# Moving the per-field projection to batch-major PSUM output, sharing the outer products between VectorE and ScalarE, and re-splitting one shared product round

A Trainium2 kernel in raw Bass, reviewed for correctness before it was run.

## The reference

~~~python
import numpy as np
import jax
import jax.numpy as jnp
def _softmax(x, axis=-1):
    return jax.nn.softmax(x, axis=axis)
def _gelu(x):
    return jax.nn.gelu(x, approximate=True)
def _silu(x):
    return jax.nn.silu(x)
def _sigmoid(x):
    return jax.nn.sigmoid(x)
def _layernorm(x, axis=-1, eps=1e-05):
    m = jnp.mean(x, axis=axis, keepdims=True)
    v = jnp.var(x, axis=axis, keepdims=True)
    return (x - m) / jnp.sqrt(v + eps)
def _scatter_add(tgt, idx, src, axis=0):
    return tgt.at[idx].add(src)
def _segment_sum(src, seg, n):
    return jax.ops.segment_sum(src, seg, n)
kernel_name = 'mk_dlrm_tower_d1_rec_r8_805dca'
def setup_inputs(seed: int=0):
    np.random.seed(seed)
    _w = jnp.asarray
    def _rec_inputs():
        import jax
        import jax.numpy as jnp
        _tk = jax.random.key(seed)
        dense_ctx = jax.random.normal(jax.random.fold_in(_tk, 190), (2048, 16), jnp.float32)
        ids = jnp.stack([jax.random.randint(jax.random.fold_in(_tk, 200 + f), (2048,), 0, v, jnp.int32) for f, v in enumerate([1000, 1000, 1250, 12500, 1000, 1250, 1250, 1000, 1000, 12500, 1000, 1000, 12500, 12500, 12500, 1000])], axis=1)
        tbl_0 = 0.05 * jax.random.normal(jax.random.fold_in(_tk, 500 + 0), (1000, 256), jnp.float32)
        tbl_1 = 0.05 * jax.random.normal(jax.random.fold_in(_tk, 500 + 1), (1000, 256), jnp.float32)
        tbl_2 = 0.05 * jax.random.normal(jax.random.fold_in(_tk, 500 + 2), (1250, 256), jnp.float32)
        tbl_3 = 0.05 * jax.random.normal(jax.random.fold_in(_tk, 500 + 3), (12500, 256), jnp.float32)
        tbl_4 = 0.05 * jax.random.normal(jax.random.fold_in(_tk, 500 + 4), (1000, 256), jnp.float32)
        tbl_5 = 0.05 * jax.random.normal(jax.random.fold_in(_tk, 500 + 5), (1250, 256), jnp.float32)
        tbl_6 = 0.05 * jax.random.normal(jax.random.fold_in(_tk, 500 + 6), (1250, 256), jnp.float32)
        tbl_7 = 0.05 * jax.random.normal(jax.random.fold_in(_tk, 500 + 7), (1000, 256), jnp.float32)
        tbl_8 = 0.05 * jax.random.normal(jax.random.fold_in(_tk, 500 + 8), (1000, 256), jnp.float32)
        tbl_9 = 0.05 * jax.random.normal(jax.random.fold_in(_tk, 500 + 9), (12500, 256), jnp.float32)
        tbl_10 = 0.05 * jax.random.normal(jax.random.fold_in(_tk, 500 + 10), (1000, 256), jnp.float32)
        tbl_11 = 0.05 * jax.random.normal(jax.random.fold_in(_tk, 500 + 11), (1000, 256), jnp.float32)
        tbl_12 = 0.05 * jax.random.normal(jax.random.fold_in(_tk, 500 + 12), (12500, 256), jnp.float32)
        tbl_13 = 0.05 * jax.random.normal(jax.random.fold_in(_tk, 500 + 13), (12500, 256), jnp.float32)
        tbl_14 = 0.05 * jax.random.normal(jax.random.fold_in(_tk, 500 + 14), (12500, 256), jnp.float32)
        tbl_15 = 0.05 * jax.random.normal(jax.random.fold_in(_tk, 500 + 15), (1000, 256), jnp.float32)
        _rk = jax.random.fold_in(_tk, 7)
        W_top1 = 0.125 * jax.random.normal(jax.random.fold_in(_tk, 801), (64, 512), jnp.float32)
        W_top2 = 0.0441942 * jax.random.normal(jax.random.fold_in(_tk, 802), (512, 256), jnp.float32)
        W_top3 = 0.0625 * jax.random.normal(jax.random.fold_in(_tk, 803), (256, 1), jnp.float32)
        b_top1 = jnp.zeros((512,), jnp.float32)
        b_top2 = jnp.zeros((256,), jnp.float32)
        return (dense_ctx, ids, tbl_0, tbl_1, tbl_2, tbl_3, tbl_4, tbl_5, tbl_6, tbl_7, tbl_8, tbl_9, tbl_10, tbl_11, tbl_12, tbl_13, tbl_14, tbl_15, W_top1, b_top1, W_top2, b_top2, W_top3)
    dense_ctx, ids, tbl_0, tbl_1, tbl_2, tbl_3, tbl_4, tbl_5, tbl_6, tbl_7, tbl_8, tbl_9, tbl_10, tbl_11, tbl_12, tbl_13, tbl_14, tbl_15, W_top1, b_top1, W_top2, b_top2, W_top3 = _rec_inputs()
    def _L0_rec_setup():
        import jax, jax.numpy as jnp
        import numpy as np
        B, F, E = (512, 16, 256)
        N_LAYERS = 3
        key = jax.random.key(seed)
        k1, k2, k3 = jax.random.split(key, 3)
        x = jax.random.normal(k1, (B, F, E), dtype=jnp.float32)
        Ws = jax.random.normal(k2, (N_LAYERS, F, F * F), dtype=jnp.float32) * 0.05
        bs = jax.random.normal(k3, (N_LAYERS, F), dtype=jnp.float32) * 0.05
        return {'x': x, 'Ws': Ws, 'bs': bs}
    _L0_rec_all = _L0_rec_setup()
    _L0_rec_in = {k: v for k, v in _L0_rec_all.items() if k in ('Ws', 'bs')}
    del _L0_rec_all
    return {'dense_ctx': dense_ctx, 'ids': ids, 'tbl_0': tbl_0, 'tbl_1': tbl_1, 'tbl_2': tbl_2, 'tbl_3': tbl_3, 'tbl_4': tbl_4, 'tbl_5': tbl_5, 'tbl_6': tbl_6, 'tbl_7': tbl_7, 'tbl_8': tbl_8, 'tbl_9': tbl_9, 'tbl_10': tbl_10, 'tbl_11': tbl_11, 'tbl_12': tbl_12, 'tbl_13': tbl_13, 'tbl_14': tbl_14, 'tbl_15': tbl_15, 'W_top1': W_top1, 'b_top1': b_top1, 'W_top2': W_top2, 'b_top2': b_top2, 'W_top3': W_top3, 'L0_rec_Ws': _L0_rec_in['Ws'], 'L0_rec_bs': _L0_rec_in['bs']}
def reference(dense_ctx, ids, tbl_0, tbl_1, tbl_2, tbl_3, tbl_4, tbl_5, tbl_6, tbl_7, tbl_8, tbl_9, tbl_10, tbl_11, tbl_12, tbl_13, tbl_14, tbl_15, W_top1, b_top1, W_top2, b_top2, W_top3, L0_rec_Ws, L0_rec_bs):
    import jax
    import jax.numpy as jnp
    def _L0_rec_ref(x, Ws, bs):
        import jax, jax.numpy as jnp
        import numpy as np
        B, F, E = (512, 16, 256)
        N_LAYERS = 3
        B_, F_, E_ = x.shape
        n_layers = Ws.shape[0]
        xk = x
        outs = []
        for i in range(n_layers):
            z = jnp.einsum('bfe,bge->bfge', x, xk).reshape(B_, F_ * F_, E_)
            z = jnp.swapaxes(z, 1, 2)
            z = jnp.einsum('bcl,oc->bol', z, Ws[i]) + bs[i][None, :, None]
            z = jax.nn.relu(z)
            z = jnp.sum(z, axis=-1)
            outs.append(z)
            xk = jnp.broadcast_to(z[:, :, None], (B_, F_, E_))
        return jnp.concatenate(outs, axis=1)
    e = jnp.stack([tbl_0[ids[:, 0]], tbl_1[ids[:, 1]], tbl_2[ids[:, 2]], tbl_3[ids[:, 3]], tbl_4[ids[:, 4]], tbl_5[ids[:, 5]], tbl_6[ids[:, 6]], tbl_7[ids[:, 7]], tbl_8[ids[:, 8]], tbl_9[ids[:, 9]], tbl_10[ids[:, 10]], tbl_11[ids[:, 11]], tbl_12[ids[:, 12]], tbl_13[ids[:, 13]], tbl_14[ids[:, 14]], tbl_15[ids[:, 15]]], axis=1)
    z = _L0_rec_ref(e, L0_rec_Ws, L0_rec_bs)
    z = z.reshape(z.shape[0], -1)
    h = jnp.concatenate([z, dense_ctx], axis=1)
    h = jnp.maximum(h @ W_top1 + b_top1, 0.0)
    h = jnp.maximum(h @ W_top2 + b_top2, 0.0)
    y = h @ W_top3
    return y
_drawn_inputs = setup_inputs
def setup_inputs(seed=0):
    import zlib
    import numpy as np
    out = dict(_drawn_inputs(seed))
    spreads = {'b_top1': (0.0, 2.0), 'b_top2': (0.0, 2.0)}
    factors = {'dense_ctx': 8.0}
    for name, (base, spread) in spreads.items():
        noise = np.random.default_rng([zlib.crc32(name.encode()), seed]).standard_normal(out[name].shape)
        drawn = base * np.exp(spread * noise) if base else spread * noise
        out[name] = jnp.asarray(drawn.astype(out[name].dtype))
    for name, factor in factors.items():
        out[name] = (out[name] * factor).astype(out[name].dtype)
    return out
~~~

## The kernel before

This version passed the check below.

~~~python
import concourse.bass as bass
from concourse import mybir
from contextlib import ExitStack
B, F, E, L, O = 2048, 16, 256, 3, 16
DENSE, H1, H2 = 16, 512, 256
P = 128
NB = B // P
NC = E // P
COLS = F * P
BANK = 512
FPB = BANK // P
NJ = COLS // BANK
TILE = P // NJ
FF = F * F
ROUNDS = [("dve", 1), ("act", 0), ("dve", 2), ("dve", 3), ("pool", 7), ("dve", 4), ("pool", 8), ("dve", 5),
          ("dve", 6)]
NR = len(ROUNDS)
DVE_ROUNDS = [r for r, (who, _) in enumerate(ROUNDS) if who == "dve"]
POOL_ROUNDS = [r for r, (who, _) in enumerate(ROUNDS) if who == "pool"]
SHARED = len(DVE_ROUNDS) - 1
DVE_RING = 3
BANKS = 3
NG = COLS * NC // BANK
HIN = L * O + DENSE
NQ = 4
FIRST_LOOP, LOOP_END, PERIODS = 2, (NB - 1) // 2, NB // 2
LAST = NB - 1
PLAN = dict(vector=(0, 1, "zsum", 2, "layer 2", 3, "layer 1", 4, 5),
            evacuations=(0, 0, 2, 2, 2, 2, 0, 0, 0),
            squares=(0, 0, 0, 0, 0, 0, 1, 1, 2),
            layer2=(0, 0, 0, 5, 5, 4, 2, 0, 0),
            layer1=(0, 0, 0, 0, 0, 0, 2, 4, 4),
            late=(3, 3, 0, 0, 0, 0, 0, 0, 0),
            ut=3)
LAST_PLAN = dict(vector=(0, 1, "zsum", 2, "layer 1", 3, "layer 2", 4, 5),
                 evacuations=(0,) * NR, squares=(0,) * NR,
                 layer2=(0, 0, 0, 0, 0, 0, 6, 5, 5),
                 layer1=(0, 0, 0, 4, 6, 6, 0, 0, 0),
                 late=PLAN["late"],
                 ut=6)
CHUNKS = (4, 4, 4, 2, 2)
NJOBS = 8
TOP_JOBS = {LAST - 1: (1, 1, 0, 0, 0, 0, 2, 1, 0), LAST: (0, 0, 0, 1, 1, 2, 1, 1, 1)}
EARLY_JOBS = 2
SCALAR_O = (8, 8)
POOL_O = 3
DRAIN = (("top", 1), ("old", 4), ("top", 1), ("old", 3), ("top", 1), ("layer 1", 8), ("top", 2), ("old", 3),
         ("top", 1), ("old", 3), ("top", 1), ("old", 3), ("top", 1), ("layer 2", 8))
def tower(nc, tables, ids, dense, w0, wu, bias0, bias12, identity, pick, w_top1, w_top2, w_top3, b_top1,
          b_top2, out):
    f32, i32, u32 = mybir.dt.float32, mybir.dt.int32, mybir.dt.uint32
    ALU = mybir.AluOpType
    ACT = mybir.ActivationFunctionType
    AX = mybir.AxisListType
    ds = bass.ds
    ctx = ExitStack()
    with ctx:
        def sb(name, shape, dt=f32):
            return ctx.enter_context(nc.sbuf_tensor(name, shape, dt))
        def sem(name):
            return ctx.enter_context(nc.semaphore(name))
        gathered = sb("gathered", [P, 2, F, E])
        xt = sb("xt", [P, 2, NC, COLS])
        squares = sb("squares", [P, NC, COLS])
        dve_prods = sb("dve_prods", [P, DVE_RING, NC, COLS])
        pool_prods = sb("pool_prods", [P, NC, COLS + COLS // 2])
        relus = sb("relus", [P, BANKS, BANK])
        u_sb = sb("u_sb", [P, BANK])
        ut_sb = sb("ut_sb", [P, 2, BANK])
        outer = sb("outer", [P, 2, O * FF])
        zsum = sb("zsum", [P, P])
        z0 = sb("z0", [P, 2, O])
        z1 = sb("z1", [P, 2, O])
        z2 = sb("z2", [P, 2, O])
        h_all = sb("h_all", [P, NB, HIN])
        idx_all = sb("idx_all", [P, NB * F], i32)
        idx = sb("idx", [P, 2, F], i32)
        w0_sb = sb("w0_sb", [P, NC, TILE])
        wu_sb = sb("wu_sb", [P, NC, TILE])
        bias0_sb = sb("bias0_sb", [P, 1])
        bias0x2 = sb("bias0x2", [P, 1])
        bias12_sb = sb("bias12_sb", [P, 2 * O])
        ident = sb("ident", [P, P])
        pick_sb = sb("pick_sb", [P, TILE])
        h2 = sb("h2", [P, 2, BANK])
        y = u_sb[0:1, :]
        wt3 = sb("wt3", [P, 2])
        bt1 = sb("bt1", [P, 4])
        bt2 = sb("bt2", [P, 2])
        zero = sb("zero", [P, 1])
        wt1 = gathered[:, 0, 0:2, :].rearrange("p a b -> p (a b)")
        wt2 = gathered[:, 0, 2:6, :].rearrange("p k n -> p (k n)")
        h_in = gathered[:, 0, 6:8, :].rearrange("p a b -> p (a b)")
        h1 = gathered[:, 0, 8:16, :].rearrange("p (m a) b -> p m (a b)", m=4)
        old_outer = squares[:].rearrange("p c n -> p (c n)")
        ps = [ctx.enter_context(nc.psum_tensor(f"ps{i}", [P, BANK], f32)) for i in range(8)]
        ps_round, ps_tr, ps_sum, ps_u = ps[0:BANKS], ps[3:5], ps[5:7], ps[7]
        idx_loaded = sem("idx_loaded")
        idx_ready = sem("idx_ready")
        idx_copied = sem("idx_copied")
        rows_loaded = [sem("rows_loaded0"), sem("rows_loaded1")]
        first_rows_loaded = [sem(f"first_rows_loaded{i}") for i in range(NJ)]
        consts_loaded = sem("consts_loaded")
        bias_ready = sem("bias_ready")
        tr_done = sem("tr_done")
        xt_ready = sem("xt_ready")
        squares_ready = sem("squares_ready")
        dve_prods_ready = sem("dve_prods_ready")
        pool_prods_ready = sem("pool_prods_ready")
        round_done = sem("round_done")
        relu_ready = sem("relu_ready")
        sum_done = sem("sum_done")
        zsum_ready = sem("zsum_ready")
        zt_done = sem("zt_done")
        z0_ready = sem("z0_ready")
        u_done = sem("u_done")
        u_copied = sem("u_copied")
        ut_done = sem("ut_done")
        ut_ready = sem("ut_ready")
        outer_ready = [sem("outer1_ready"), sem("outer2_ready")]
        layer_done = [sem("layer1_done"), sem("layer2_done")]
        old_outer_ready = sem("old_outer_ready")
        pool_outer_ready = sem("pool_outer_ready")
        vector_layer_done = sem("vector_layer_done")
        kept = sem("kept")
        dense_loaded = sem("dense_loaded")
        top_zeroed = sem("top_zeroed")
        top_loaded = sem("top_loaded")
        top_done = sem("top_done")
        top_ready = sem("top_ready")
        stored = sem("stored")
        block = ctx.enter_context(nc.Block())
        NCONST, NTOP = 7, 5
        def periods(eng, step):
            for k in range(FIRST_LOOP):
                for s in range(2):
                    step(k, s)
            with eng.Fori(FIRST_LOOP, LOOP_END) as k:
                for s in range(2):
                    step(k, s)
            for k in range(LOOP_END, PERIODS):
                for s in range(2):
                    step(k, s)
        def plan(k, s):
            return LAST_PLAN if isinstance(k, int) and 2 * k + s == LAST else PLAN
        def top_jobs(k, s, r):
            if not isinstance(k, int) or 2 * k + s not in TOP_JOBS:
                return []
            t = 2 * k + s
            start = sum(TOP_JOBS[LAST - 1]) * (t == LAST) + sum(TOP_JOBS[t][:r])
            return [divmod(i, NJOBS) for i in range(start, start + TOP_JOBS[t][r])]
        first_drain_job = sum(map(sum, TOP_JOBS.values()))
        def outer_view(l, o, n):
            return outer[:, l, FF * o:FF * (o + n)].rearrange("p (o f g) -> p o f g", o=n, f=F)
        def u_view(r, l, o, n):
            u = ut_sb[:, r, :].rearrange("p (f m) -> p m f", m=TILE)[:, O * l + o:O * l + o + n, :]
            return u.unsqueeze(3).to_broadcast([P, n, F, F])
        def z_view(z, r, n):
            return z[:, r, :].unsqueeze(1).unsqueeze(1).to_broadcast([P, n, F, F])
        def has(k, s, lag):
            return not isinstance(k, int) or 0 <= 2 * k + s - lag < NB
        def wait(eng, semaphore, value):
            if not isinstance(value, int) or value > 0:
                eng.wait_ge(semaphore, value)
        def slot(table, r):
            return range(sum(table[:r]), sum(table[:r + 1]))
        def halves(d):
            if d == F // 2:
                return [(0, d * P, 0, d * P)]
            return [(0, d * P, 0, (F - d) * P), ((F - d) * P, 0, (F - d) * P, d * P)]
        @block.gpsimd
        def _(pool):
            pool.wait_ge(idx_loaded, 16)
            def gather(k, r):
                b = 2 * k + r
                if not (isinstance(k, int) and k == 0):
                    used = NG * (b - 1)
                    pool.wait_ge(tr_done, used)
                nc.gpsimd.tensor_copy(idx[:, r, :], idx_all[:, ds(F * b, F)]).then_inc(idx_copied, 1)
                copied = b + 1
                if not isinstance(k, int):
                    copied = pool.to_reg(copied)
                pool.wait_ge(idx_loaded, 16)
                pool.wait_ge(idx_copied, copied)
                first = isinstance(k, int) and k == 0 and r == 0
                for f in range(F):
                    pool.indirect_dma_start(
                        out=gathered[:, r, f, :], out_offset=None, in_=tables[f],
                        in_offset=bass.IndirectOffsetOnAxis(ap=idx[:, r, f:f + 1].bitcast(u32), axis=0),
                    ).then_inc(first_rows_loaded[f // FPB] if first else rows_loaded[r], 16)
            def products(k, s):
                t = 2 * k + s
                pool.wait_ge(xt_ready, NG * (t + 1))
                for i, r in enumerate(POOL_ROUNDS):
                    wait(pool, round_done, NR * (t - 1) + r + 1)
                    for c in range(NC):
                        for a, b, o, n in halves(ROUNDS[r][1]):
                            last = nc.gpsimd.tensor_tensor(pool_prods[:, c, COLS * i + o:COLS * i + o + n],
                                                           xt[:, s, c, a:a + n], xt[:, s, c, b:b + n], ALU.mult)
                    last.then_inc(pool_prods_ready, 1)
                pool.wait_ge(round_done, NR * t + DVE_ROUNDS[SHARED - DVE_RING] + 1)
                for a, b, o, n in halves(ROUNDS[DVE_ROUNDS[SHARED]][1]):
                    last = nc.gpsimd.tensor_tensor(dve_prods[:, SHARED % DVE_RING, 1, o:o + n],
                                                   xt[:, s, 1, a:a + n], xt[:, s, 1, b:b + n], ALU.mult)
                last.then_inc(pool_prods_ready, 1)
            def step(k, s):
                if has(k, s, 0):
                    products(k, s)
                if has(k, s, -2):
                    gather(k + 1, s)
            gather(0, 0)
            gather(0, 1)
            periods(pool, step)
            r = (LAST - 1) % 2
            pool.wait_ge(round_done, NR * LAST + ROUNDS.index(("act", 0)) + 1)
            pool.wait_ge(ut_ready, LAST)
            pool.wait_ge(layer_done[0], LAST)
            nc.gpsimd.tensor_tensor(old_outer.rearrange("p (o f g) -> p o f g", o=O, f=F), u_view(r, 1, 0, O),
                                    z_view(z1, r, O), ALU.mult).then_inc(old_outer_ready, 1)
            r = LAST % 2
            pool.wait_ge(ut_ready, NB)
            for l in range(2):
                pool.wait_ge(layer_done[l], NB - 1 - l)
                pool.wait_ge((z0_ready, layer_done[0])[l], NB)
                if l:
                    pool.wait_ge(vector_layer_done, 1)
                nc.gpsimd.tensor_tensor(outer_view(l, O - POOL_O, POOL_O), u_view(r, l, O - POOL_O, POOL_O),
                                        z_view((z0, z1)[l], r, POOL_O), ALU.mult).then_inc(pool_outer_ready, 1)
        @block.sync
        def _(sp):
            sp.dma_start(idx_all[:], ids).then_inc(idx_loaded, 16)
            for dst, src in ((ident[:], identity), (w0_sb[:], w0), (wu_sb[:], wu), (bias0_sb[:], bias0),
                             (bias12_sb[:], bias12), (pick_sb[:], pick)):
                sp.dma_start(dst, src).then_inc(consts_loaded, 16)
            sp.dma_start(h_all[:, :, L * O:L * O + DENSE], dense).then_inc(consts_loaded, 16)
            sp.wait_ge(top_zeroed, 1)
            for dst, src in ((wt1[0:HIN, :], w_top1), (wt2, w_top2), (wt3[:], w_top3),
                             (bt1[:], b_top1), (bt2[:], b_top2)):
                sp.dma_start(dst, src).then_inc(top_loaded, 16)
            for n, size in enumerate(CHUNKS):
                start = P * sum(CHUNKS[:n])
                sp.wait_ge(top_ready, NJOBS * (n + 1))
                sp.dma_start(out[:, start:start + P * size], y[:, 0:P * size]).then_inc(stored, 16)
            sp.wait_ge(stored, 16 * len(CHUNKS))
        @block.vector
        def _(dve):
            nc.vector.memset(zero[:], 0.0)
            dve.wait_ge(consts_loaded, 16 * NCONST)
            nc.vector.tensor_tensor(bias0x2[:], bias0_sb[:], bias0_sb[:], ALU.add).then_inc(bias_ready, 1)
            def products(k, s, i):
                t, n_dve = 2 * k + s, len(DVE_ROUNDS)
                if i == 0:
                    dve.wait_ge(xt_ready, NG * (t + 1))
                if i >= DVE_RING:
                    dve.wait_ge(round_done, NR * t + DVE_ROUNDS[i - DVE_RING] + 1)
                else:
                    wait(dve, round_done, NR * (t - 1) + DVE_ROUNDS[i - DVE_RING] + 1)
                for c in range(1 if i == SHARED else NC):
                    for a, b, o, n in halves(ROUNDS[DVE_ROUNDS[i]][1]):
                        last = nc.vector.tensor_tensor(dve_prods[:, i % DVE_RING, c, o:o + n],
                                                       xt[:, s, c, a:a + n], xt[:, s, c, b:b + n], ALU.mult)
                last.then_inc(dve_prods_ready, 1)
            def outer_product(k, s, l):
                t = 2 * k + s
                r = (s - 1 - l) % 2
                z = (z0, z1)[l]
                dve.wait_ge((z0_ready, layer_done[0])[l], t - l)
                dve.wait_ge(ut_ready, t - l)
                wait(dve, layer_done[l], t - 1 - l)
                nc.vector.tensor_tensor(outer_view(l, 0, O), u_view(r, l, 0, O), z_view(z, r, O),
                                        ALU.mult).then_inc(outer_ready[l], 1)
            def keep(k, s, l):
                t = 2 * k + s
                lag = (1, 2, 2)[l]
                if l == 2:
                    dve.wait_ge(layer_done[1], t - 1)
                done = nc.vector.tensor_copy(h_all[:, ds(t - lag, 1), O * l:O * (l + 1)],
                                             (z0, z1, z2)[l][:, (s - lag) % 2, :].unsqueeze(1))
                if l == 2:
                    done.then_inc(kept, 1)
            def step(k, s):
                t = 2 * k + s
                if isinstance(k, int) and t == LAST - 1:
                    dve.wait_ge(tr_done, NG * LAST)
                    nc.vector.memset(h_in, 0.0)
                    nc.vector.memset(wt1, 0.0).then_inc(top_zeroed, 1)
                for part in plan(k, s)["vector"]:
                    if part == "zsum":
                        if has(k, s, 1):
                            dve.wait_ge(sum_done, NR * t)
                            nc.vector.tensor_copy(zsum[:], ps_sum[(s - 1) % 2][:, 0:P]).then_inc(zsum_ready, 1)
                    elif part == "layer 2":
                        if has(k, s, 2):
                            outer_product(k, s, 1)
                            keep(k, s, 1)
                    elif part == "layer 1":
                        if has(k, s, 1):
                            dve.wait_ge(zt_done, t)
                            nc.vector.tensor_copy(z0[:, (s - 1) % 2, :],
                                                  ps_sum[(s - 1) % 2][:, P:P + O]).then_inc(z0_ready, 1)
                            outer_product(k, s, 0)
                            keep(k, s, 0)
                    elif has(k, s, 0):
                        products(k, s, part)
                if has(k, s, 2):
                    keep(k, s, 2)
            periods(dve, step)
            dve.wait_ge(sum_done, NR * NB)
            nc.vector.tensor_copy(zsum[:], ps_sum[LAST % 2][:, 0:P]).then_inc(zsum_ready, 1)
            dve.wait_ge(zt_done, NB)
            nc.vector.tensor_copy(z0[:, LAST % 2, :], ps_sum[LAST % 2][:, P:P + O]).then_inc(z0_ready, 1)
            dve.wait_ge(ut_ready, NB)
            for l in range(2):
                z, z_out = (z0, z1, z2)[l:l + 2]
                dve.wait_ge((z0_ready, layer_done[0])[l], NB)
                if l:
                    dve.wait_ge(vector_layer_done, 1)
                dve.wait_ge(layer_done[l], NB - 1 - l)
                for o, n in ((0, SCALAR_O[l]), (SCALAR_O[l], O - POOL_O - SCALAR_O[l])):
                    nc.vector.tensor_tensor(outer_view(l, o, n), u_view(LAST % 2, l, o, n),
                                            z_view(z, LAST % 2, n), ALU.mult).then_inc(outer_ready[l], 1)
                dve.wait_ge(outer_ready[l], NB + 1 - l)
                for o in range(SCALAR_O[l], O):
                    if o == O - POOL_O:
                        dve.wait_ge(pool_outer_ready, l + 1)
                    pre = outer[:, l, FF * o:FF * (o + 1)]
                    done = nc.vector.scalar_tensor_tensor(
                        out=pre, in0=pre, scalar=bias12_sb[:, O * l + o:O * l + o + 1],
                        in1=zero[:, 0:1].to_broadcast([P, FF]), op0=ALU.add, op1=ALU.max,
                        accum_out=z_out[:, LAST % 2, o:o + 1])
                done.then_inc(vector_layer_done, 1)
            for b, l in ((LAST, 0), (LAST - 1, 1), (LAST - 1, 2), (LAST, 1), (LAST, 2)):
                if l == 2:
                    dve.wait_ge(layer_done[1], b + 1)
                    if b == LAST:
                        dve.wait_ge(vector_layer_done, 2)
                done = nc.vector.tensor_copy(h_all[:, b:b + 1, O * l:O * (l + 1)],
                                             (z0, z1, z2)[l][:, b % 2, :].unsqueeze(1))
                if l == 2:
                    done.then_inc(kept, 1)
        @block.scalar
        def _(act):
            act.wait_ge(bias_ready, 1)
            def evacuate(k, r, g):
                b = 2 * k + r
                if g == 0:
                    wait(act, round_done, NR * (b - 1))
                act.wait_ge(tr_done, NG * b + g + 1)
                nc.scalar.activation(xt[:, r, g % NC, BANK * (g // NC):BANK * (g // NC + 1)], ps_tr[g % 2][:, :],
                                     ACT.Copy).then_inc(xt_ready, 1)
            def square(k, r, q):
                b = 2 * k + r
                if q == 0:
                    act.wait_ge(xt_ready, NG * (b + 1))
                    wait(act, round_done, NR * (b - 1) + ROUNDS.index(("act", 0)) + 1)
                c, half = divmod(q * NC, NQ)
                n = COLS * NC // NQ
                cols = slice(half * n // NC, half * n // NC + n)
                nc.scalar.activation(squares[:, c, cols], xt[:, r, c, cols], ACT.Square).then_inc(squares_ready, 1)
            def relu(k, s, r):
                t = 2 * k + s
                act.wait_ge(round_done, NR * t + r + 1)
                wait(act, sum_done, NR * t + r - BANKS + 1)
                n = BANK // 2 if ROUNDS[r][1] == F // 2 else BANK
                twice = ROUNDS[r][1] > 0
                nc.scalar.activation(relus[:, r % BANKS, 0:n], ps_round[r % BANKS][:, 0:n], ACT.Relu,
                                     bias=(bias0x2 if twice else bias0_sb)[:, 0:1],
                                     scale=2.0 if twice else 1.0).then_inc(relu_ready, 1)
            def layer(b, parity, l, o, products=None, last_o=O - 1):
                if o == 0:
                    if products is None:
                        act.wait_ge(outer_ready[l], b + 1 if l == 0 or not isinstance(b, int) or b < LAST else b)
                    else:
                        act.wait_ge(old_outer_ready, 1)
                pre = (outer[:, l, :] if products is None else products)[:, FF * o:FF * (o + 1)]
                done = nc.scalar.activation(pre, pre, ACT.Relu, bias=bias12_sb[:, O * l + o:O * l + o + 1],
                                            accum_out=(z1, z2)[l][:, parity, o:o + 1])
                if o == last_o:
                    done.then_inc(layer_done[l], 1)
            def top(n, j):
                if n == 0 and j == 0:
                    act.wait_ge(top_loaded, 16 * NTOP)
                cols = P * CHUNKS[n]
                act.wait_ge(top_done, NJOBS * n + j + 1)
                bank = ps_tr[j % 2][:, 0:cols]
                if j == 0:
                    done = nc.scalar.activation(h_in[0:HIN, 0:cols], bank[0:HIN, :], ACT.Copy)
                elif j < 5:
                    done = nc.scalar.activation(h1[:, j - 1, 0:cols], bank, ACT.Relu, bias=bt1[:, j - 1:j])
                elif j < 7:
                    done = nc.scalar.activation(h2[:, j - 5, 0:cols], bank, ACT.Relu, bias=bt2[:, j - 5:j - 4])
                else:
                    if n:
                        act.wait_ge(stored, 16 * n)
                    done = nc.scalar.activation(y[:, 0:cols], bank[0:1, :], ACT.Copy)
                done.then_inc(top_ready, 1)
            def step(k, s):
                t = 2 * k + s
                for r in range(NR):
                    if has(k, s, 0):
                        relu(k, s, r)
                    if r == 1 and has(k, s, 0):
                        act.wait_ge(u_done, t + 1)
                        nc.scalar.activation(u_sb[:], ps_u[:, :], ACT.Copy).then_inc(u_copied, 1)
                    if r == plan(k, s)["ut"] and has(k, s, 0):
                        act.wait_ge(ut_done, t + 1)
                        wait(act, outer_ready[1], t - 1)
                        nc.scalar.activation(ut_sb[:, s, :], ps_u[:, :], ACT.Copy).then_inc(ut_ready, 1)
                    if has(k, s, -1):
                        for g in slot(plan(k, s)["evacuations"], r):
                            evacuate(k + (s + 1) // 2, (s + 1) % 2, g)
                    if has(k, s, -1):
                        for q in slot(plan(k, s)["squares"], r):
                            square(k + (s + 1) // 2, (s + 1) % 2, q)
                    if has(k, s, 2):
                        for o in slot(plan(k, s)["layer2"], r):
                            layer(t - 2, s, 1, o)
                    if has(k, s, 2):
                        for o in slot(plan(k, s)["late"], r):
                            layer(t - 2, s, 0, O - sum(PLAN["late"]) + o)
                    if has(k, s, 1):
                        for o in slot(plan(k, s)["layer1"], r):
                            layer(t - 1, (s - 1) % 2, 0, o)
                    for n, j in top_jobs(k, s, r):
                        top(n, j)
            for g in range(NG):
                evacuate(0, 0, g)
            for q in range(NQ):
                square(0, 0, q)
            periods(act, step)
            job, old, new = first_drain_job, 0, [0, 0]
            for what, count in DRAIN + (("top", NJOBS * len(CHUNKS)),):
                for _ in range(count):
                    if what == "top" and job < NJOBS * len(CHUNKS):
                        top(*divmod(job, NJOBS))
                        job += 1
                    elif what == "old":
                        layer(LAST - 1, (LAST - 1) % 2, 1, old, old_outer)
                        old += 1
                    elif what != "top":
                        l = int(what[-1]) - 1
                        layer(LAST, LAST % 2, l, new[l], last_o=SCALAR_O[l] - 1)
                        new[l] += 1
        @block.tensor
        def _(pe):
            pe.wait_ge(bias_ready, 1)
            def transposes(k, r, g):
                b = 2 * k + r
                if isinstance(k, int) and b == 0:
                    pe.wait_ge(first_rows_loaded[g // NC], 16 * FPB)
                elif g == 0:
                    pe.wait_ge(rows_loaded[r], 16 * F * k + 16 * F * r)
                wait(pe, xt_ready, NG * b + g - 1)
                if isinstance(k, int) and b == LAST and g == 0:
                    pe.wait_ge(top_ready, EARLY_JOBS)
                for i in range(FPB):
                    last = nc.tensor.transpose(ps_tr[g % 2][:, P * i:P * (i + 1)],
                                               gathered[:, r, FPB * (g // NC) + i, P * (g % NC):P * (g % NC + 1)],
                                               ident[:])
                last.then_inc(tr_done, 1)
            def contract(k, s, r):
                t = 2 * k + s
                who, d = ROUNDS[r]
                n = BANK // 2 if d == F // 2 else BANK
                if who == "act":
                    pe.wait_ge(squares_ready, NQ * (t + 1))
                    src = squares[:]
                elif who == "dve":
                    i = DVE_ROUNDS.index(r)
                    pe.wait_ge(dve_prods_ready, len(DVE_ROUNDS) * t + i + 1)
                    src = dve_prods[:, i % DVE_RING, :, :]
                else:
                    i = POOL_ROUNDS.index(r)
                    pe.wait_ge(pool_prods_ready, (len(POOL_ROUNDS) + 1) * t + i + 1)
                    src = pool_prods[:, :, COLS * i:COLS * i + NJ * n]
                wait(pe, relu_ready, NR * t + r - BANKS + 1)
                for c in range(NC):
                    if r == DVE_ROUNDS[SHARED] and c == 1:
                        pe.wait_ge(pool_prods_ready, (len(POOL_ROUNDS) + 1) * (t + 1))
                    for j in range(NJ):
                        last = nc.tensor.matmul(ps_round[r % BANKS][TILE * j:TILE * (j + 1), 0:n],
                                                w0_sb[:, c, :], src[:, c, n * j:n * (j + 1)],
                                                start=(c == 0), stop=(c == NC - 1))
                last.then_inc(round_done, 1)
            def add_up(k, s, r):
                b = 2 * k + s
                pe.wait_ge(relu_ready, NR * b + r + 1)
                if r == 0:
                    wait(pe, zsum_ready, b - 1)
                for j in range(FPB // 2 if ROUNDS[r][1] == F // 2 else FPB):
                    last = nc.tensor.matmul(ps_sum[s][TILE * j:TILE * (j + 1), 0:P], pick_sb[:],
                                            relus[:, r % BANKS, P * j:P * (j + 1)],
                                            start=(r == 0), stop=(r == NR - 1))
                last.then_inc(sum_done, 1)
            def top(n, j):
                cols = P * CHUNKS[n]
                bank = ps_tr[j % 2]
                job = NJOBS * n + j
                if job >= 2:
                    pe.wait_ge(top_ready, job - 1)
                if job in (0, EARLY_JOBS):
                    pe.wait_ge(xt_ready, NG * (LAST if job == 0 else NB))
                if j == 0:
                    pe.wait_ge(kept, sum(CHUNKS[:n + 1]))
                    for i in range(CHUNKS[n]):
                        last = nc.tensor.transpose(bank[0:HIN, P * i:P * (i + 1)], h_all[:, sum(CHUNKS[:n]) + i, :],
                                                   ident[:])
                elif j < 5:
                    pe.wait_ge(top_ready, NJOBS * n + 1)
                    if n == 0 and j == 1:
                        pe.wait_ge(top_loaded, 16 * NTOP)
                    last = nc.tensor.matmul(bank[:, 0:cols], wt1[:, P * (j - 1):P * j], h_in[:, 0:cols],
                                            start=True, stop=True)
                elif j < 7:
                    m = j - 5
                    for c in range(4):
                        pe.wait_ge(top_ready, NJOBS * n + 2 + c)
                        last = nc.tensor.matmul(bank[:, 0:cols], wt2[:, H2 * c + P * m:H2 * c + P * (m + 1)],
                                                h1[:, c, 0:cols], start=(c == 0), stop=(c == 3))
                else:
                    for m in range(2):
                        pe.wait_ge(top_ready, NJOBS * n + 6 + m)
                        last = nc.tensor.matmul(bank[0:1, 0:cols], wt3[:, m:m + 1], h2[:, m, 0:cols],
                                                start=(m == 0), stop=(m == 1))
                last.then_inc(top_done, 1)
            def step(k, s):
                t = 2 * k + s
                for r in range(NR):
                    if has(k, s, 0):
                        contract(k, s, r)
                    if r == 0 and has(k, s, 1):
                        add_up(k + (s - 1) // 2, (s - 1) % 2, NR - 1)
                    if r >= 1 and has(k, s, 0):
                        add_up(k, s, r - 1)
                    if r == 2 and has(k, s, 0):
                        pe.wait_ge(u_copied, t + 1)
                        for i in range(FPB):
                            last = nc.tensor.transpose(ps_u[:, P * i:P * (i + 1)], u_sb[:, P * i:P * (i + 1)],
                                                       ident[:])
                        last.then_inc(ut_done, 1)
                    if r == 2 and has(k, s, 1):
                        pe.wait_ge(zsum_ready, t)
                        nc.tensor.matmul(ps_sum[(s - 1) % 2][:, P:P + O], zsum[:], pick_sb[:, 0:O],
                                         start=True, stop=True).then_inc(zt_done, 1)
                    if has(k, s, -1):
                        for g in slot(plan(k, s)["evacuations"], r):
                            transposes(k + (s + 1) // 2, (s + 1) % 2, g)
                    if r == 0 and has(k, s, 0):
                        wait(pe, ut_ready, t)
                        pe.wait_ge(xt_ready, NG * (t + 1))
                        for c in range(NC):
                            for j in range(NJ):
                                last = nc.tensor.matmul(ps_u[TILE * j:TILE * (j + 1), :], wu_sb[:, c, :],
                                                        xt[:, s, c, BANK * j:BANK * (j + 1)],
                                                        start=(c == 0), stop=(c == NC - 1))
                        last.then_inc(u_done, 1)
                    for n, j in top_jobs(k, s, r):
                        top(n, j)
            for g in range(NG):
                transposes(0, 0, g)
            periods(pe, step)
            for job in range(first_drain_job, NJOBS * len(CHUNKS)):
                if job == first_drain_job:
                    add_up(LAST // 2, LAST % 2, NR - 1)
                if job == first_drain_job + 1:
                    pe.wait_ge(zsum_ready, NB)
                    nc.tensor.matmul(ps_sum[LAST % 2][:, P:P + O], zsum[:], pick_sb[:, 0:O],
                                     start=True, stop=True).then_inc(zt_done, 1)
                top(*divmod(job, NJOBS))
def kernel(**inputs):
    import numpy as np
    import concourse.bacc as bacc
    from concourse import mybir as mb
    from concourse.bass_utils import run_bass_kernel_spmd
    f4 = np.float32
    get = lambda n: np.asarray(inputs[n])
    Ws, bs = get("L0_rec_Ws"), get("L0_rec_bs")
    wt = Ws.reshape(L, O, NC, P).transpose(3, 2, 0, 1)
    w0 = np.zeros((P, NC, TILE), f4)
    w0[:, :, :O] = wt[:, :, 0]
    bias0 = np.zeros((NJ, TILE), f4)
    bias0[:, :O] = bs[0]
    pick = np.zeros((NJ, TILE, TILE), f4)
    pick[:, np.arange(O), np.arange(O)] = 1
    arrays = {f"tbl_{f}": get(f"tbl_{f}") for f in range(F)} | {
        "ids": np.ascontiguousarray(get("ids").reshape(NB, P, F).transpose(1, 0, 2)).reshape(P, NB * F),
        "dense": np.ascontiguousarray(get("dense_ctx").reshape(NB, P, DENSE).transpose(1, 0, 2)),
        "w0": w0,
        "wu": np.ascontiguousarray(wt[:, :, 1:].reshape(P, NC, TILE)),
        "bias0": bias0.reshape(P, 1),
        "bias12": np.ascontiguousarray(np.broadcast_to(bs[1:].reshape(1, 2 * O), (P, 2 * O))),
        "identity": np.eye(P, dtype=f4),
        "pick": pick.reshape(P, TILE),
        "w_top1": get("W_top1"),
        "w_top2": np.ascontiguousarray(get("W_top2").reshape(4, P, H2).transpose(1, 0, 2)).reshape(P, 4 * H2),
        "w_top3": np.ascontiguousarray(get("W_top3").reshape(2, P).T),
        "b_top1": np.ascontiguousarray(get("b_top1").reshape(4, P).T),
        "b_top2": np.ascontiguousarray(get("b_top2").reshape(2, P).T),
    }
    nc = bacc.Bacc("TRN2", target_bir_lowering=False, num_devices=1)
    aps = [nc.dram_tensor(f"in_{n}", a.shape, mb.dt.from_np(a.dtype), kind="ExternalInput").ap()
           for n, a in arrays.items()]
    out = nc.dram_tensor("out_y", (1, B), mb.dt.float32, kind="ExternalOutput").ap()
    tower(nc, aps[:F], *aps[F:], out)
    r = run_bass_kernel_spmd(nc, [{f"in_{n}": a for n, a in arrays.items()}], core_ids=[0])
    return np.asarray(r.results[0]["out_y"]).reshape(B, 1)
~~~

## The change

The projection U used by layers 1 and 2 is now computed with the batch on the partitions: slices of `xt` are the stationary operand and `wu_sb` streams past, so the four transposes and second copy per block go away. ScalarE takes the last four `g` columns of each steady-state outer product as per-partition scaled copies, and VectorE keeps the first twelve. VectorE produces `z0` earlier so that ScalarE can start, and the shared distance-6 product is split so that Pool does only the first piece of chunk 1. `y` gets its own buffer because `u_sb` is now double-buffered and live.

~~~diff
--- before.py
+++ after.py
@@ -24,21 +24,24 @@
 HIN = L * O + DENSE
 NQ = 4
 FIRST_LOOP, LOOP_END, PERIODS = 2, (NB - 1) // 2, NB // 2
 LAST = NB - 1
-PLAN = dict(vector=(0, 1, "zsum", 2, "layer 2", 3, "layer 1", 4, 5),
+PLAN = dict(vector=(0, 1, "zsum", 2, "z0", "layer 2", 3, "layer 1", 4, 5),
             evacuations=(0, 0, 2, 2, 2, 2, 0, 0, 0),
             squares=(0, 0, 0, 0, 0, 0, 1, 1, 2),
             layer2=(0, 0, 0, 5, 5, 4, 2, 0, 0),
             layer1=(0, 0, 0, 0, 0, 0, 2, 4, 4),
             late=(3, 3, 0, 0, 0, 0, 0, 0, 0),
-            ut=3)
-LAST_PLAN = dict(vector=(0, 1, "zsum", 2, "layer 1", 3, "layer 2", 4, 5),
+            u=3,
+            outer=(3, 2))
+LAST_PLAN = dict(vector=(0, 1, "zsum", 2, "z0", "layer 1", 3, "layer 2", 4, 5),
                  evacuations=(0,) * NR, squares=(0,) * NR,
                  layer2=(0, 0, 0, 0, 0, 0, 6, 5, 5),
                  layer1=(0, 0, 0, 4, 6, 6, 0, 0, 0),
                  late=PLAN["late"],
-                 ut=6)
+                 u=6,
+                 outer=(3, 2))
+SCALAR_G = (4, 4)
 CHUNKS = (4, 4, 4, 2, 2)
 NJOBS = 8
 TOP_JOBS = {LAST - 1: (1, 1, 0, 0, 0, 0, 2, 1, 0), LAST: (0, 0, 0, 1, 1, 2, 1, 1, 1)}
 EARLY_JOBS = 2
@@ -64,10 +67,9 @@
         squares = sb("squares", [P, NC, COLS])
         dve_prods = sb("dve_prods", [P, DVE_RING, NC, COLS])
         pool_prods = sb("pool_prods", [P, NC, COLS + COLS // 2])
         relus = sb("relus", [P, BANKS, BANK])
-        u_sb = sb("u_sb", [P, BANK])
-        ut_sb = sb("ut_sb", [P, 2, BANK])
+        u_sb = sb("u_sb", [P, 2, F * 2 * O])
         outer = sb("outer", [P, 2, O * FF])
         zsum = sb("zsum", [P, P])
         z0 = sb("z0", [P, 2, O])
         z1 = sb("z1", [P, 2, O])
@@ -75,16 +77,16 @@
         h_all = sb("h_all", [P, NB, HIN])
         idx_all = sb("idx_all", [P, NB * F], i32)
         idx = sb("idx", [P, 2, F], i32)
         w0_sb = sb("w0_sb", [P, NC, TILE])
-        wu_sb = sb("wu_sb", [P, NC, TILE])
+        wu_sb = sb("wu_sb", [P, NC, 2 * O])
         bias0_sb = sb("bias0_sb", [P, 1])
         bias0x2 = sb("bias0x2", [P, 1])
         bias12_sb = sb("bias12_sb", [P, 2 * O])
         ident = sb("ident", [P, P])
         pick_sb = sb("pick_sb", [P, TILE])
         h2 = sb("h2", [P, 2, BANK])
-        y = u_sb[0:1, :]
+        y = sb("y", [1, BANK])
         wt3 = sb("wt3", [P, 2])
         bt1 = sb("bt1", [P, 4])
         bt2 = sb("bt2", [P, 2])
         zero = sb("zero", [P, 1])
@@ -113,13 +115,12 @@
         zsum_ready = sem("zsum_ready")
         zt_done = sem("zt_done")
         z0_ready = sem("z0_ready")
         u_done = sem("u_done")
-        u_copied = sem("u_copied")
-        ut_done = sem("ut_done")
-        ut_ready = sem("ut_ready")
+        u_ready = sem("u_ready")
         outer_ready = [sem("outer1_ready"), sem("outer2_ready")]
         layer_done = [sem("layer1_done"), sem("layer2_done")]
+        scalar_outer_ready = [sem("scalar_outer1_ready"), sem("scalar_outer2_ready")]
         old_outer_ready = sem("old_outer_ready")
         pool_outer_ready = sem("pool_outer_ready")
         vector_layer_done = sem("vector_layer_done")
         kept = sem("kept")
@@ -152,12 +153,14 @@
         first_drain_job = sum(map(sum, TOP_JOBS.values()))
         def outer_view(l, o, n):
             return outer[:, l, FF * o:FF * (o + n)].rearrange("p (o f g) -> p o f g", o=n, f=F)
         def u_view(r, l, o, n):
-            u = ut_sb[:, r, :].rearrange("p (f m) -> p m f", m=TILE)[:, O * l + o:O * l + o + n, :]
+            u = u_sb[:, r, :].rearrange("p (f m) -> p m f", m=2 * O)[:, O * l + o:O * l + o + n, :]
             return u.unsqueeze(3).to_broadcast([P, n, F, F])
         def z_view(z, r, n):
             return z[:, r, :].unsqueeze(1).unsqueeze(1).to_broadcast([P, n, F, F])
+        def vector_g(b, l):
+            return F - SCALAR_G[l] if not isinstance(b, int) or b < LAST - l else F
         def has(k, s, lag):
             return not isinstance(k, int) or 0 <= 2 * k + s - lag < NB
         def wait(eng, semaphore, value):
             if not isinstance(value, int) or value > 0:
@@ -198,9 +201,9 @@
                             last = nc.gpsimd.tensor_tensor(pool_prods[:, c, COLS * i + o:COLS * i + o + n],
                                                            xt[:, s, c, a:a + n], xt[:, s, c, b:b + n], ALU.mult)
                     last.then_inc(pool_prods_ready, 1)
                 pool.wait_ge(round_done, NR * t + DVE_ROUNDS[SHARED - DVE_RING] + 1)
-                for a, b, o, n in halves(ROUNDS[DVE_ROUNDS[SHARED]][1]):
+                for a, b, o, n in halves(ROUNDS[DVE_ROUNDS[SHARED]][1])[:1]:
                     last = nc.gpsimd.tensor_tensor(dve_prods[:, SHARED % DVE_RING, 1, o:o + n],
                                                    xt[:, s, 1, a:a + n], xt[:, s, 1, b:b + n], ALU.mult)
                 last.then_inc(pool_prods_ready, 1)
             def step(k, s):
@@ -212,14 +215,14 @@
             gather(0, 1)
             periods(pool, step)
             r = (LAST - 1) % 2
             pool.wait_ge(round_done, NR * LAST + ROUNDS.index(("act", 0)) + 1)
-            pool.wait_ge(ut_ready, LAST)
+            pool.wait_ge(u_ready, LAST)
             pool.wait_ge(layer_done[0], LAST)
             nc.gpsimd.tensor_tensor(old_outer.rearrange("p (o f g) -> p o f g", o=O, f=F), u_view(r, 1, 0, O),
                                     z_view(z1, r, O), ALU.mult).then_inc(old_outer_ready, 1)
             r = LAST % 2
-            pool.wait_ge(ut_ready, NB)
+            pool.wait_ge(u_ready, NB)
             for l in range(2):
                 pool.wait_ge(layer_done[l], NB - 1 - l)
                 pool.wait_ge((z0_ready, layer_done[0])[l], NB)
                 if l:
@@ -254,22 +257,23 @@
                 if i >= DVE_RING:
                     dve.wait_ge(round_done, NR * t + DVE_ROUNDS[i - DVE_RING] + 1)
                 else:
                     wait(dve, round_done, NR * (t - 1) + DVE_ROUNDS[i - DVE_RING] + 1)
-                for c in range(1 if i == SHARED else NC):
-                    for a, b, o, n in halves(ROUNDS[DVE_ROUNDS[i]][1]):
+                for c in range(NC):
+                    for a, b, o, n in halves(ROUNDS[DVE_ROUNDS[i]][1])[1 if (i, c) == (SHARED, 1) else 0:]:
                         last = nc.vector.tensor_tensor(dve_prods[:, i % DVE_RING, c, o:o + n],
                                                        xt[:, s, c, a:a + n], xt[:, s, c, b:b + n], ALU.mult)
                 last.then_inc(dve_prods_ready, 1)
             def outer_product(k, s, l):
                 t = 2 * k + s
                 r = (s - 1 - l) % 2
                 z = (z0, z1)[l]
                 dve.wait_ge((z0_ready, layer_done[0])[l], t - l)
-                dve.wait_ge(ut_ready, t - l)
+                dve.wait_ge(u_ready, t - l)
                 wait(dve, layer_done[l], t - 1 - l)
-                nc.vector.tensor_tensor(outer_view(l, 0, O), u_view(r, l, 0, O), z_view(z, r, O),
-                                        ALU.mult).then_inc(outer_ready[l], 1)
+                g = vector_g(t - 1 - l, l)
+                nc.vector.tensor_tensor(outer_view(l, 0, O)[:, :, :, 0:g], u_view(r, l, 0, O)[:, :, :, 0:g],
+                                        z_view(z, r, O)[:, :, :, 0:g], ALU.mult).then_inc(outer_ready[l], 1)
             def keep(k, s, l):
                 t = 2 * k + s
                 lag = (1, 2, 2)[l]
                 if l == 2:
@@ -292,13 +296,15 @@
                     elif part == "layer 2":
                         if has(k, s, 2):
                             outer_product(k, s, 1)
                             keep(k, s, 1)
-                    elif part == "layer 1":
+                    elif part == "z0":
                         if has(k, s, 1):
                             dve.wait_ge(zt_done, t)
                             nc.vector.tensor_copy(z0[:, (s - 1) % 2, :],
                                                   ps_sum[(s - 1) % 2][:, P:P + O]).then_inc(z0_ready, 1)
+                    elif part == "layer 1":
+                        if has(k, s, 1):
                             outer_product(k, s, 0)
                             keep(k, s, 0)
                     elif has(k, s, 0):
                         products(k, s, part)
@@ -308,9 +314,9 @@
             dve.wait_ge(sum_done, NR * NB)
             nc.vector.tensor_copy(zsum[:], ps_sum[LAST % 2][:, 0:P]).then_inc(zsum_ready, 1)
             dve.wait_ge(zt_done, NB)
             nc.vector.tensor_copy(z0[:, LAST % 2, :], ps_sum[LAST % 2][:, P:P + O]).then_inc(z0_ready, 1)
-            dve.wait_ge(ut_ready, NB)
+            dve.wait_ge(u_ready, NB)
             for l in range(2):
                 z, z_out = (z0, z1, z2)[l:l + 2]
                 dve.wait_ge((z0_ready, layer_done[0])[l], NB)
                 if l:
@@ -365,9 +371,23 @@
                 twice = ROUNDS[r][1] > 0
                 nc.scalar.activation(relus[:, r % BANKS, 0:n], ps_round[r % BANKS][:, 0:n], ACT.Relu,
                                      bias=(bias0x2 if twice else bias0_sb)[:, 0:1],
                                      scale=2.0 if twice else 1.0).then_inc(relu_ready, 1)
+            def scalar_products(b, parity, l):
+                first = vector_g(b, l)
+                if first == F:
+                    return
+                act.wait_ge((z0_ready, layer_done[0])[l], b + 1)
+                wait(act, layer_done[l], b)
+                for g in range(first, F):
+                    done = nc.scalar.activation(
+                        outer_view(l, 0, O)[:, :, :, g],
+                        u_sb[:, parity, :].rearrange("p (f m) -> p m f", m=2 * O)[:, O * l:O * (l + 1), :],
+                        ACT.Copy, scale=(z0, z1)[l][:, parity, g:g + 1])
+                done.then_inc(scalar_outer_ready[l], 1)
             def layer(b, parity, l, o, products=None, last_o=O - 1):
+                if o == 0 and products is None and vector_g(b, l) < F:
+                    act.wait_ge(scalar_outer_ready[l], b + 1)
                 if o == 0:
                     if products is None:
                         act.wait_ge(outer_ready[l], b + 1 if l == 0 or not isinstance(b, int) or b < LAST else b)
                     else:
@@ -398,21 +418,24 @@
                 t = 2 * k + s
                 for r in range(NR):
                     if has(k, s, 0):
                         relu(k, s, r)
-                    if r == 1 and has(k, s, 0):
+                    if r == plan(k, s)["u"] and has(k, s, 0):
                         act.wait_ge(u_done, t + 1)
-                        nc.scalar.activation(u_sb[:], ps_u[:, :], ACT.Copy).then_inc(u_copied, 1)
-                    if r == plan(k, s)["ut"] and has(k, s, 0):
-                        act.wait_ge(ut_done, t + 1)
+                        if SCALAR_G[1]:
+                            wait(act, scalar_outer_ready[1], t - 1)
                         wait(act, outer_ready[1], t - 1)
-                        nc.scalar.activation(ut_sb[:, s, :], ps_u[:, :], ACT.Copy).then_inc(ut_ready, 1)
+                        nc.scalar.activation(u_sb[:, s, :], ps_u[:, :], ACT.Copy).then_inc(u_ready, 1)
                     if has(k, s, -1):
                         for g in slot(plan(k, s)["evacuations"], r):
                             evacuate(k + (s + 1) // 2, (s + 1) % 2, g)
                     if has(k, s, -1):
                         for q in slot(plan(k, s)["squares"], r):
                             square(k + (s + 1) // 2, (s + 1) % 2, q)
+                    if r == plan(k, s)["outer"][1] and has(k, s, 2):
+                        scalar_products(t - 2, s, 1)
+                    if r == plan(k, s)["outer"][0] and has(k, s, 1):
+                        scalar_products(t - 1, (s - 1) % 2, 0)
                     if has(k, s, 2):
                         for o in slot(plan(k, s)["layer2"], r):
                             layer(t - 2, s, 1, o)
                     if has(k, s, 2):
@@ -531,28 +554,21 @@
                     if r == 0 and has(k, s, 1):
                         add_up(k + (s - 1) // 2, (s - 1) % 2, NR - 1)
                     if r >= 1 and has(k, s, 0):
                         add_up(k, s, r - 1)
-                    if r == 2 and has(k, s, 0):
-                        pe.wait_ge(u_copied, t + 1)
-                        for i in range(FPB):
-                            last = nc.tensor.transpose(ps_u[:, P * i:P * (i + 1)], u_sb[:, P * i:P * (i + 1)],
-                                                       ident[:])
-                        last.then_inc(ut_done, 1)
                     if r == 2 and has(k, s, 1):
                         pe.wait_ge(zsum_ready, t)
                         nc.tensor.matmul(ps_sum[(s - 1) % 2][:, P:P + O], zsum[:], pick_sb[:, 0:O],
                                          start=True, stop=True).then_inc(zt_done, 1)
                     if has(k, s, -1):
                         for g in slot(plan(k, s)["evacuations"], r):
                             transposes(k + (s + 1) // 2, (s + 1) % 2, g)
-                    if r == 0 and has(k, s, 0):
-                        wait(pe, ut_ready, t)
-                        pe.wait_ge(xt_ready, NG * (t + 1))
-                        for c in range(NC):
-                            for j in range(NJ):
-                                last = nc.tensor.matmul(ps_u[TILE * j:TILE * (j + 1), :], wu_sb[:, c, :],
-                                                        xt[:, s, c, BANK * j:BANK * (j + 1)],
+                    if r == 1 and has(k, s, 0):
+                        wait(pe, u_ready, t)
+                        for f in range(F):
+                            for c in range(NC):
+                                last = nc.tensor.matmul(ps_u[:, 2 * O * f:2 * O * (f + 1)],
+                                                        xt[:, s, c, P * f:P * (f + 1)], wu_sb[:, c, :],
                                                         start=(c == 0), stop=(c == NC - 1))
                         last.then_inc(u_done, 1)
                     for n, j in top_jobs(k, s, r):
                         top(n, j)
@@ -585,9 +601,9 @@
     arrays = {f"tbl_{f}": get(f"tbl_{f}") for f in range(F)} | {
         "ids": np.ascontiguousarray(get("ids").reshape(NB, P, F).transpose(1, 0, 2)).reshape(P, NB * F),
         "dense": np.ascontiguousarray(get("dense_ctx").reshape(NB, P, DENSE).transpose(1, 0, 2)),
         "w0": w0,
-        "wu": np.ascontiguousarray(wt[:, :, 1:].reshape(P, NC, TILE)),
+        "wu": np.ascontiguousarray(wt[:, :, 1:].reshape(P, NC, 2 * O)),
         "bias0": bias0.reshape(P, 1),
         "bias12": np.ascontiguousarray(np.broadcast_to(bs[1:].reshape(1, 2 * O), (P, 2 * O))),
         "identity": np.eye(P, dtype=f4),
         "pick": pick.reshape(P, TILE),
~~~

## The check

The check is the build for the chip, then a run in the instruction-level simulator with its race detector on. The run must end, and the outputs must be finite and agree with the reference within bounds. The ways it can end:

A. it passes
B. a data race: two accesses to the same memory (SBUF, PSUM or DRAM) that nothing orders, a PSUM bank conflict among them
C. a semaphore race: a wait that different increments can meet, or an increment or clear that is not ordered with a wait and can change what the wait sees
D. deadlock or hang: instructions wait on each other for ever, whether the build finds the cycle, the simulator stops, or the run times out
E. NaN or inf turns up in an output or on the way
F. wrong values: finite, but they differ from the reference by more than the check allows
G. a read of memory that was never written or still holds another tile's data, or an access out of bounds
H. the build refuses the kernel: no space, an operand or instruction that the hardware rules do not allow, or a check of the builder such as low-precision accumulation
I. the chip stops the program with an error

## The review, before the run

**U in PSUM.** `xt` columns are f*128+b and its partitions are e. With `xt[:, s, c, P * f:P * (f + 1)]` stationary and `wu_sb[:, c, :]` moving, the output is [batch, 32] at columns 32f. Sixteen fields fill 512 columns, exactly one bank.
- Each f closes its c=0, c=1 pair before the next `start`. That start clears written-bits but no data, so earlier columns survive, as the Trainium skill's PSUM page describes.
- `u_view` reads column 32f+16l+o, which matches the `wu` packing.

**Dropped `xt_ready` wait on PE.** The matmuls now follow `contract(k, s, 1)`. It waits `squares_ready` NQ*(t+1), and ScalarE began those squares only after `xt_ready` NG*(t+1). Round 0's VectorE products give a second chain. Reuse of `xt` two blocks later waits `round_done`, whose last increment follows the U matmuls on PE. Safe.

**`ps_u`.** PE waits `u_ready` ≥ t before rewriting it, and ScalarE copies after `u_done` ≥ t+1. No other engine touches that bank.

**`u_sb[:, s]` reuse.** The copy at step t overwrites block t-2.
- VectorE's last reader is covered by `outer_ready[1]` ≥ t-1. ScalarE's is covered by `scalar_outer_ready[1]` ≥ t-1, raised at r=2, before the r=3 copy (r=6 in the last step).
- The layer-1 readers come earlier on the same engines.
- Pool's final reads use blocks 14 and 15, which are never overwritten.

**ScalarE reading its own `u_sb` with no direct wait.** For layer 1, `z0_ready` ≥ t follows `zt_done`. PE issues that matmul at r=2, after waiting `u_ready` ≥ t at r=1. For layer 2, `layer_done[0]` ≥ t-1 is a later self-wait. Ordered.

**`outer`.** Both writers wait `layer_done[l]` for the previous block. `layer` at o=0 waits both `scalar_outer_ready[l]` and `outer_ready[l]`. VectorE writes g 0..11 and ScalarE writes g 12..15 concurrently, interleaved but with no shared byte. A detector using bounding ranges would object; one using exact footprints would not.

**`z0` and `z1` reuse.** `z0` of block b is rewritten at step b+3. VectorE waited `layer_done[0]` ≥ b+1 at step b+2, after ScalarE's use. In the steps, `z1` is written and rewritten by ScalarE in order, with `scalar_outer_ready[1]` waited in between.

**Counts.**
- `vector_g` gives 12 for layer-1 blocks 0..14 and layer-2 blocks 0..13. It gives 16 for the drain blocks, which skip the new wait.
- `outer_ready` reaches 15 and 14 in the steps, then 17 and 16 after the two drain pieces. The drain waits `NB + 1 - l` agree.
- At t=0, 1 and 2, non-positive waits are skipped and the `has` guards match.

**Deadlock.** At step t, VectorE's "z0" needs PE r=2, which needs products 0 and 1, `zsum` and ScalarE's relu 1. None of these depends on VectorE's later work. ScalarE's u copy at r=3 needs VectorE's layer-2 outer product, which follows "z0" and whose own waits need only `layer_done[0]` from r=1 and older values. In the last step the copy at r=6 waits for a layer-2 outer product that follows product 3. No cycle found.

**Shared round.** `halves(6)` is (768,·,0,1280) and (0,·,1280,768). Pool writes 0:1280 of c=1, and VectorE writes all of c=0 plus 1280:2048. Both wait `round_done` 9t+4. PE waits `dve_prods_ready` before c=0 and `pool_prods_ready` before c=1.

**`ps_sum`.** The next writer of that bank follows a `contract` that waits on a VectorE product issued after the z0 read.

**Space and shapes.** `u_sb` plus `y` take 6 KiB per partition, the same as the old pair. Semaphore count is unchanged. The scaled copy is [P,16,16] on both sides with a [P,1] scale, and the sliced broadcast operands keep three free dimensions.

**Numerics.** Everything stays fp32 with the same products.

**Least trusted place.** The interleaved concurrent writes into `outer`, then `ACT.Copy` with a pointer scale, a form the earlier version did not use.

A 80%, B 8%, C 1%, D 3%, E 1%, F 3%, G 1%, H 3%, I 0%.
Forecast: A

## The result

The version passed the check.

## An earlier try

An earlier version of this change failed with a data race:

~~~text
RaceCondition: Single-core race (core 0)
WRITE(u_sb) without proper synchronization with prior op READ(u_sb) which is Activation instruction #85, but this WRITE is only synchronized with Activation instructions through #78.
Prior Instruction I-1299 : ACT Activation out=[dt.float32@outer_set+4111:[[8192, 128], [16, 256]]] in=[dt.float32@u_sb_set+16:[[1024, 128], [1, 16], [32, 16]], 0, dt.float32@z1_set+15:[[32, 128], [1, 1]], 0] func=ActivationFunctionType.Copy  update:S[scalar_outer2_ready]++1
Current Instruction I-1305 : ACT Activation wait:S[outer2_ready]>=1 out=[dt.float32@u_sb_set:[[1024, 128], [1, 512]]] in=[dt.float32@ps7_set:[[512, 128], [1, 512]], 0, 1, 0] func=ActivationFunctionType.Copy  update:S[u_ready]++1
~~~

From that version to this one:

~~~diff
--- before.py
+++ after.py
@@ -421,6 +421,8 @@
                         relu(k, s, r)
                     if r == plan(k, s)["u"] and has(k, s, 0):
                         act.wait_ge(u_done, t + 1)
+                        if SCALAR_G[1]:
+                            wait(act, scalar_outer_ready[1], t - 1)
                         wait(act, outer_ready[1], t - 1)
                         nc.scalar.activation(u_sb[:, s, :], ps_u[:, :], ACT.Copy).then_inc(u_ready, 1)
                     if has(k, s, -1):
~~~

## Why

The place that decided the outcome is the reuse of `u_sb[:, s, :]`. At step t, ScalarE copies block t into the half that held block t-2. ScalarE itself has just read that half in `scalar_products(t - 2, s, 1)` at r=2.

The earlier try failed there. Its report can be matched to a step. The read has `u_sb_set+16`, `z1_set+15` and output `outer_set+4111`. That is half 0, layer-2 columns, and g=15, since 4111 = 4096 + 15. The write carries `outer2_ready]>=1`, so t - 1 = 1 and t = 2.

Both instructions are on ScalarE, in code order, and the detector still refused them. The write was synchronized only through Activation instruction #78, and the read was #85.

The two lines added since then close the pair: `if SCALAR_G[1]:` and `wait(act, scalar_outer_ready[1], t - 1)`. Before the copy at step t, ScalarE has issued layer-2 products for blocks 0 to t-2. That is t-1 increments, so the wait needs exactly the newest one. In the last step the copy moves to r=6 and waits for 14. The products for block 13, issued at r=2, supply that increment.

`layer` waits on the same semaphore at o=0, but in steady steps it does so at r=3, after the copy in code order. That wait came too late to help.

The layer-1 readers of the same half needed no new line. At step t-1, `layer` for block t-2 waits `act.wait_ge(scalar_outer_ready[l], b + 1)` and `outer_ready[0]`. ScalarE has therefore seen both readers finish before step t.

**Outer products.** Each writer waits for the previous block's `layer_done[l]`. VectorE writes g 0 to 11 and ScalarE writes g 12 to 15, so their strided footprints share no element. The passing run accepted the interleaving. `layer` waits for both halves. In the last step layer 1 starts at r=3, right after the ScalarE products, and without the `scalar_outer_ready[l]` wait there nothing would order its reads of the four ScalarE columns (not run). Layer 2 starts after the copy, so the wait before the copy covers it as well.

**`ps_u`.** The loop is `for f in range(F):` outside `for c in range(NC):`. Each output now covers all 128 partitions, and all sixteen fields share one bank. The Trainium skill's PSUM page says a first matmul clears the written-bits of the whole bank on the quadrants it touches. The old order, c outside, was safe because each j had its own quadrant. Kept here, it would clear earlier fields' bits, so c=1 would overwrite c=0 for all fields but the last (not run).

**`z0`.** VectorE rewrites a half at step b+3. At step b+2 it waited `layer_done[0]` ≥ b+1, which follows ScalarE's use of that half as a scale.

**`y`.** The first output job runs in step 15 at r=5, while half 0 of `u_sb` still holds block 14 for Pool's `old_outer`. An alias onto that half would have clobbered partition 0 of it or raced (not run). `y = sb("y", [1, BANK])` removes the clash.

**Shared round.** In chunk 1, Pool writes columns 0 to 1279 and VectorE 1280 to 2047. PE waits `dve_prods_ready` before the round and `pool_prods_ready` before c=1.

The evidence tests only one wait by leaving it out. The other orderings rest on the code and on the one pass. Nothing shown says whether the change is faster.

## On a chip

The pass does not show timing or the error margin on a chip. The interleaved writes by VectorE and ScalarE into `outer`, and the ScalarE copies with a per-partition scale, have no chip run shown. The Trainium skill's VectorE page reports stale reads between consecutive same-engine instructions with no semaphore, including a ScalarE accumulator output used as the next scale. Here the `layer_done[0]` wait separates `z1` from its use as a scale.

## The review in hindsight

The forecast was right. The deciding step was in the `u_sb[:, s]` paragraph: it named `scalar_outer_ready[1]` ≥ t-1 as the cover for ScalarE's own layer-2 reads and placed its increment at r=2, before the copy. That is the wait whose absence failed the earlier try.

One step in that paragraph was right but brief: "The layer-1 readers come earlier on the same engines." They come one step before the layer-2 readers whose semaphores the copy waits on. The tool message counts synchronization "through #78", so a wait for a later compute instruction of an engine covers that engine's earlier compute instructions. The waits in `layer` at o=0 one step earlier cover them a second time.

The `halves(6)` tuples were also written wrongly. The code gives (0, 768, 0, 1280) and (1280, 0, 1280, 768), so the first source offsets are 0 and 1280, not 768 and 0. The destination ranges and the conclusion are unaffected.

The concern over interleaved writes to `outer` was left resting on how the detector measures footprints. The disjoint elements were worked out correctly, and the pass settled it for the detector.

## What to carry to other kernels

When work moves to another engine, list that engine as a new reader of every buffer it now reads and look for a semaphore wait before each rewrite, even when the rewrite is on the same engine. Check that the wait stands before the rewrite in code order, because a wait on the same semaphore a few lines later does not protect that rewrite. When matmul outputs move from separate quadrants to columns of one bank, finish each accumulation pair before the next start.
